# A change to a kernel

A Trainium2 kernel in Tile for eight cores. Each change is traced through the code before it is run; then its result is given, and at the end why.

## The inputs

From the reference program:

~~~python
kernel_name = 'mk_seq_preln_d1_jaxref_r4_d8db09'
~~~

The reference program's inputs, by name, type and shape, before any split over the cores:

~~~text
L0_attn_x: bfloat16 [8, 1024, 512]
L0_attn_W_to_kv: bfloat16 [128, 512]
L0_attn_W_compress: bfloat16 [64, 128]
L0_attn_ln_gamma: bfloat16 [64]
L0_attn_ln_beta: bfloat16 [64]
L0_attn_W_q_comp: bfloat16 [64, 64]
L0_attn_W_kv_comp: bfloat16 [128, 64]
L0_attn_W_comp2lat: bfloat16 [128, 64]
L0_attn_W_out_res: bfloat16 [512, 128]
L0_attn_b_out_res: bfloat16 [512]
L0_ffn_W1: bfloat16 [2048, 512]
L0_ffn_W2: bfloat16 [512, 2048]
L0_ffn_W3: bfloat16 [2048, 512]
~~~

## The kernel

This version passes the check below. Parts that the changes do not touch are left out, as marked.

~~~python
import math
import ml_dtypes
import numpy as np
import concourse.bass as bass
from concourse import mybir
BF = mybir.dt.bfloat16
F32 = mybir.dt.float32
ALU = mybir.AluOpType
ACTF = mybir.ActivationFunctionType
AX = mybir.AxisListType
T, D, H, C = 1024, 512, 2048, 64
NT = T // 128
FILL_END = 22.0
PR = {}
NB = {}
CHUNKS = [(0, 1), (2, 3), (4, 5), (6,), (7,)]
NC = len(CHUNKS)
COF = {i: (c, a) for c, g in enumerate(CHUNKS) for a, i in enumerate(g)}
CW = 256
WINO = (1, 2)
KEEP = ("DVE", "POOL")
SLIP, GRACE = 0.5, 0.1
PRE = 0.6
GROUPS = [(0, 1), (2, 3), (4, 5, 6, 7)]
def input_shard_spec():
    eight = ("core_a", "core_b", "hbm")
    return {
        "L0_attn_x": (eight, None, None),
        "L0_ffn_W1": (eight, None),
        "L0_ffn_W3": (eight, None),
        "L0_ffn_W2": (eight, None),
    }
def _hadamard(n):
    h = np.ones((1, 1), np.float32)
    while h.shape[0] < n:
        h = np.block([[h, h], [h, -h]])
    return h
def _consts():
    ident = np.eye(128, dtype=np.float32)
    t = np.arange(128)
    mask = np.where(t[None, :] <= t[:, None], 0.0, -1e30).astype(np.float32)
    had = _hadamard(128)
    dsum = np.tile(np.eye(64, dtype=np.float32), (2, 2))
# ... lines 44 to 49 left out
    pq = pk / 8.0
    c = np.concatenate([ident, pk, pq, dsum, mask, had, -had], 1)
    inv = 1.0 / 10000.0 ** (np.arange(0, C, 2, dtype=np.float32) / C)
    fr = np.arange(T, dtype=np.float32)[:, None] * inv[None, :].astype(np.float32)
    cos = np.concatenate([np.cos(fr), np.cos(fr)], 1).T
    sin = np.concatenate([np.sin(fr), np.sin(fr)], 1).T
    tab = np.concatenate([cos, sin], 0)
    return c.astype(ml_dtypes.bfloat16), tab.astype(ml_dtypes.bfloat16)
class Plan:
    SLOTS = {"mm": 5, "tr": 2}
    LAT = 0.2
    TICK, PHASE = 3.4133, 1.743
    def __init__(self, filler):
        self.ops = []
        self.avail = {}
        self.filler = filler
        self.cols = {}
        self.mode = {}
    def at(self, key, t):
        self.avail[key] = t
    def op(self, eng, dur, fn, deps=(), out=None, prio=0.0, alloc=None, free=(), after=(), af=None):
        self.ops.append(
            dict(eng=eng, dur=dur, fn=fn, deps=list(deps) + list(after), out=out, prio=prio, alloc=alloc, free=list(free), n=len(self.ops), af=af)
        )
    def rate(self, k):
        for q in range(k + 1):
            if q not in self.mode:
                hot = self.cols.get(q - 1, 0) >= 3060
                self.mode[q] = (2 if self.mode.get(q - 1, 0) else 1) if hot else 0
        return (1200.0, 2400.0, 1950.0)[self.mode[k]]
    def stream(self, t, cols):
        while cols > 1e-6:
            k = int((t + self.PHASE + 1e-9) / self.TICK)
            room = (k + 1) * self.TICK - self.PHASE - t
            r = self.rate(k)
            c = min(cols, r * room)
            self.cols[k] = self.cols.get(k, 0) + c
            t += c / r
            cols -= c
            if c == r * room:
                t += 1e-6
        return t
    CRIT = 6.5
    def run(self):
        self.cols, self.mode = {}, {}
        first = self.go([o for o in self.ops if o["prio"] <= self.CRIT and o["out"] != "W2g"], {})
        ideal = {}
        for o in first:
            if o["out"] != "fill" and o["eng"] in KEEP:
                ideal.setdefault(o["eng"], []).append((o["t"], o["end"], o["out"]))
        self.cols, self.mode = {}, {}
        return self.go(self.ops, ideal)
    def go(self, ops, ideal):
        ready, eng_t = dict(self.avail), {"PE": 0.45}
        slots = {k: [0.0] * v for k, v in self.SLOTS.items()}
# ... lines 105 to 166 left out
def kernel(tc, ins, outs):
# ... lines 168 to 170 left out
    V, S, G, PE = nc.vector, nc.scalar, nc.gpsimd, nc.tensor
# ... lines 172 to 175 left out
    with ExitStack() as es:
        cst = es.enter_context(tc.sbuf_pool(name="cst", bufs=1))
        wk = es.enter_context(tc.sbuf_pool(name="wk", bufs=2))
# ... lines 179 to 181 left out
        WP = [cst.tile([128, 8, 2, 4, 128], BF, name=f"WP{b}") for b in range(2)]
        W2g = cst.tile([128, 8, 16, 64], BF, name="W2g")
        evd = [nc.dram_tensor(f"evd{i}", [8, 128, 512], BF) for i in range(5)]
        ev = list(evd) + [cst.tile([128, 8, 512], BF, name=f"ev{i}") for i in range(5, NT - 1)]
        ev += [cst.tile([128, 8, 256], BF, name=f"ev{NT - 1 + i}") for i in range(2)]
# ... lines 187 to 193 left out
        def mm(shape, name):
            return mmp.tile(shape, F32, name=name, tag="mm")
        def tr(shape, name):
            return trp.tile(shape, BF, name=name, tag="tr")
        zt = cst.tile([128, 128], BF, name="zt")
        V.memset(zt[:], 0.0)
        fil = filp.tile([128, 128], F32, name="fil")
        def filler(n):
            for _ in range(n):
                PE.matmul(fil[:], lhsT=zt[:], rhs=zt[:], start=True, stop=True)
        wtk = cst.tile([128, 512], BF, name="wtk")
        cs = cst.tile([128, 896], BF, name="cs")
        ident, pk, pq, dsum = (cs[0 : (128, 64, 64, 128)[z], 128 * z : 128 * z + 128] for z in range(4))
        mask, had, nhad = (cs[:, 128 * z : 128 * z + 128] for z in range(4, 7))
        wcp = cst.tile([64, 128], BF, name="wcp")
        gam = cst.tile([64, 1], BF, name="gam")
        GB = cst.tile([64, 65], BF, name="GB")
        xa = cst.tile([128, 4, 512], BF, name="xa")
        xb = cst.tile([128, 4, 512], BF, name="xb")
        xr = x[0].rearrange("(i p) d -> p i d", p=128)
        xt = [xa[:, i, :] for i in range(4)] + [xb[:, i, :] for i in range(4)]
        w13 = cst.tile([128, 2, 2, 512], BF, name="w13", tag="hA")
        wq = cst.tile([64, 64], BF, name="wq")
        wkv = cst.tile([64, 2, 64], BF, name="wkv")
        tab = cst.tile([128, T], BF, name="tab")
        w2 = cst.tile([64, 2048], BF, name="w2", tag="hC")
        wo = cst.tile([128, 4, 128], BF, name="wo")
        wcl = cst.tile([128, 64], BF, name="wcl")
        Gaug = cst.tile([65, 512], BF, name="Gaug")
        WN = ("L0_ffn_W1", "L0_ffn_W3")
# ... lines 224 to 246 left out
        dume = cst.tile([128, 1], F32, name="dume")
        S.activation(out=dume[:], in_=zt[:, 0:1], func=ACTF.Exp)
        pw = cst.tile([128, 8], F32, name="pw")
        V.memset(pw[:], -0.5)
        AT = cst.tile([128, 4, 65], BF, name="AT")
        V.memset(AT[:], 1.0)
        Waug = cst.tile([65, 321], BF, name="Waug")
        V.memset(Waug[:, 320:321], 0.0)
        V.memset(Waug[64:65, 320:321], 1.0)
        chn = [cst.tile([128, len(g), 65], BF, name=f"chn{gi}") for gi, g in enumerate(GROUPS)]
        for t in chn:
            V.memset(t[:, :, 64:65], 1.0)
        PL = Plan(filler)
        A = PL.at
# ... lines 261 to 266 left out
        XK = ["x0", "x1", "x2", "x2", "x4", "x4", "x6", "x6"]
        tl = {}
        def dve(n, mode=1):
            return 0.07 + n / mode * 0.00104
        def act(n):
            return 0.05 + n * 0.00084
        def pe(n):
            return n / 2400.0
        wm = cst.tile([128, 6], F32, name="wm")
        wmv = cst.tile([128, 2], F32, name="wmv")
        wtc = cst.tile([128, 512], BF, name="wtc")
        wcst = cst.tile([128, 6], F32, name="wcst")
        wcmv = cst.tile([128, 2], F32, name="wcmv")
        wcc = cst.tile([128, 64], BF, name="wcc")
        def f():
            V.bn_stats(out=wm[:], in_=wtk[:])
            V.bn_aggr(out=wmv[:], in_=wm[:])
            V.tensor_scalar(out=wtc[:], in0=wtk[:], scalar1=wmv[:, 0:1], scalar2=None, op0=ALU.subtract)
        op("DVE", 1.2, f, ["wtk"], "wtc", 0)
        def f():
            tl["wcT"] = tr([128, 64], "wcT")
            PE.transpose(tl["wcT"][:], wcp[:], cs[0:64, 0:64])
        op("PE", pe(64), f, ["wcp", "id"], "wcT", 0, alloc=("tr", "wcT"))
        def f():
            V.bn_stats(out=wcst[:], in_=tl["wcT"][:])
            V.bn_aggr(out=wcmv[:], in_=wcst[:])
            V.tensor_scalar(out=wcc[:], in0=tl["wcT"][:], scalar1=wcmv[:, 0:1], scalar2=None, op0=ALU.subtract)
        op("DVE", 0.55, f, ["wcT"], "wcc", 0, free=["wcT"])
        def f():
            tl["aps"] = mm([128, 4, 64], "aps")
            for k in range(4):
                PE.matmul(tl["aps"][:, k, :], lhsT=wtc[:, k * 128:(k + 1) * 128], rhs=wcc[:], start=True, stop=True)
# ... lines 299 to 301 left out
        wTb = cst.tile([128, 2, 2, 4, 128], BF, name="wTb", tag="hB")
        for b in range(2):
            for n in range(2):
                def f(b=b, n=n):
                    t = tl["tpw", b, n] = mmp.tile([128, 4, 128], BF, name="tpw", tag="mm")
                    for k in range(4):
                        PE.transpose(t[:, k, :], w13[:, n, b, k * 128:(k + 1) * 128], ident)
                op("PE", pe(512), f, [f"w13_{b}{n}", "id"], ("tpw", b, n), 1 + b, after=W1_AFTER if b else [], alloc=("mm", ("tpw", b, n)))
                def f(b=b, n=n):
                    (S.copy if n or b else V.tensor_copy)(out=wTb[:, b, n], in_=tl["tpw", b, n][:])
# ... lines 312 to 315 left out
            def f(b=b):
                inc = cc.remote_dma_broadcast_einops(
                    WP[b][:], wTb[:, b], remote_sem=cc.sems[b], repeat="R p n k h -> S p R n k h"
                )
                cc.wait_inc(cc.sems[b], inc, acquire=[WP[b][:]])
            op("POOL", 0.1, f, [("wT", b, 0), ("wT", b, 1)], ("bct", b), 0)
            op("BC", 5.83, lambda: None, [("bct", b)], ("WP", b), 0)
        gamf = cst.tile([64, 1], F32, name="gamf")
        wts = cst.tile([64, 320], BF, name="wts")
        op("POOL", 0.18, lambda: G.tensor_scalar(out=gamf[:], in0=gam[:], scalar1=8.0, scalar2=None, op0=ALU.mult), ["gam"], "gamf", 0)
        op("DVE", 0.15, lambda: V.tensor_scalar(out=GB[:, 0:64], in0=cs[0:64, 0:64], scalar1=gamf[:], scalar2=None, op0=ALU.mult), ["gamf", "GBb", "id"], "GB", 3)
        def f():
            wtp = tl["wtp"] = mm([64, 320], "wtp")
            PE.matmul(wtp[:, 0:128], lhsT=wq[:], rhs=pq, start=True, stop=True)
            PE.matmul(wtp[:, 128:256], lhsT=wkv[:, 0, :], rhs=pk, start=True, stop=True)
            PE.matmul(wtp[:, 256:320], lhsT=wkv[:, 1, :], rhs=cs[0:64, 0:64], start=True, stop=True)
        op("PE", pe(320), f, ["wqkv", "cs"], "wtp", 3, alloc=("mm", "wtp"))
        op("ACT", act(320), lambda: S.copy(out=wts[:], in_=tl["wtp"][:]), ["wtp"], "wts", 3, free=["wtp"])
        def f():
            tl["wap"] = mm([65, 320], "wap")
            PE.matmul(tl["wap"][:], lhsT=GB[:], rhs=wts[:], start=True, stop=True)
        op("PE", pe(320), f, ["GB", "wts"], "wap", 3, alloc=("mm", "wap"))
        op("ACT", act(320), lambda: S.copy(out=Waug[:, 0:320], in_=tl["wap"][:]), ["wap"], "Waug", 3, free=["wap"])
        sq = cst.tile([128, NT], F32, name="sq")
        xmv = cst.tile([128, 2, 2], F32, name="xmv")
        qr = [cst.tile([128, 128 * len(g)], BF, name=f"qr{gi}") for gi, g in enumerate(GROUPS)]
        kr = cst.tile([128, T], BF, name="kr")
        va = cst.tile([128, NT, 65], BF, name="va")
        VT_AFTER = {1: [("qr", 0)], 2: [("xn", 1)]}
        def front(gi, pr):
# ... lines 346 to 349 left out
            tsl = slice(i0 * 128, i0 * 128 + w)
            c0k = ("c0", gi)
            for a, i in enumerate(g):
                def f(i=i):
                    t = tl["tp", i] = tr([128, 4, 128], "tp")
                    for k in range(4):
                        PE.transpose(t[:, k, :], xt[i][:, k * 128:(k + 1) * 128], ident)
                op("PE", pe(512), f, [XK[i], "id"], ("tp", i), pr, after=[("xn", 0)] if i >= 5 else [], alloc=("tr", ("tp", i)))
                def f(i=i):
                    tl["xT", i] = wk.tile([128, 4, 128], BF, name="xT", bufs=3)
                    (V.tensor_copy)(out=tl["xT", i][:], in_=tl["tp", i][:])
                op("DVE", dve(512, 2), f, [("tp", i)], ("xT", i), pr, free=[("tp", i)])
                def f(i=i):
                    junk = wk.tile([128, 512], BF, name="junk", tag="xn")
                    S.activation(out=junk[:], in_=xt[i], func=ACTF.Square, accum_out=sq[:, i:i + 1])
                if gi:
                    op("ACT", 0.62, f, [XK[i]], ("sq", i), pr + 0.5, after=[("x1", 1)] if i >= 4 else [])
                else:
                    def f(i=i):
                        st = wk.tile([128, 6], F32, name="st")
                        V.bn_stats(out=st[:], in_=xt[i])
                        V.bn_aggr(out=xmv[:, i, :], in_=st[:])
                    op("DVE", 0.7, f, [XK[i]], ("sq", i), pr + 0.5)
                def f(i=i, a=a):
                    if a == 0:
                        tl[c0k] = mm([128, n, 65], "c0")
                    for k in range(4):
                        PE.matmul(tl[c0k][:, a, :], lhsT=tl["xT", i][:, k, :], rhs=AT[:, k, :], start=(k == 0), stop=(k == 3))
                op("PE", pe(260), f, [("xT", i), "AT"] + ([(c0k, a - 1)] if a else []), (c0k, a), pr, alloc=("mm", c0k) if a == 0 else None)
            cq = wk.tile([128, n, 64], F32, name=f"cq{n}", bufs=1)
            c0s = wk.tile([128, n, 65], F32, name=f"c0s{n}", bufs=1)
            v0 = wk.tile([128, n], F32, name=f"v0{n}")
            nm2 = wk.tile([128, n], F32, name=f"nm2{n}")
            vd = wk.tile([128, n], F32, name=f"vd{n}")
            ve = wk.tile([128, n], F32, name=f"ve{n}")
            vt = wk.tile([128, n], F32, name=f"vt{n}")
            rr = wk.tile([128, n], F32, name=f"rr{n}")
            chT = cst.tile([65, w], BF, name=f"chT{gi}")
            if gi == 0:
                op("DVE", 0.07, lambda: V.tensor_scalar(out=ve[:], in0=xmv[:, :, 1], scalar1=64e-5, scalar2=64e-10, op0=ALU.mult, op1=ALU.add), [("sq", i) for i in g], ("ve", gi), pr)
                def f():
                    V.tensor_copy(out=c0s[:], in_=tl[c0k][:])
                    V.tensor_tensor(out=cq[:], in0=c0s[:, :, 0:64], in1=c0s[:, :, 0:64], op=ALU.mult)
                    V.tensor_reduce(out=v0[:], in_=cq[:], axis=AX.X, op=ALU.add)
                    V.tensor_tensor(out=vt[:], in0=ve[:], in1=v0[:], op=ALU.add)
                op("DVE", 0.44 + 3 * dve(64 * n), f, [(c0k, n - 1), ("ve", gi)], ("vt", gi), pr, free=[c0k])
            else:
                op("ACT", act(65 * n), lambda: S.copy(out=c0s[:], in_=tl[c0k][:]), [(c0k, n - 1)], ("c0s", gi), pr, free=[c0k])
                def f():
                    V.scalar_tensor_tensor(out=nm2[:], in0=c0s[:, :, 64], scalar=-1.0 / (512.0 * 512.0), in1=c0s[:, :, 64], op0=ALU.mult, op1=ALU.mult)
                    V.scalar_tensor_tensor(out=vd[:], in0=sq[:, i0:i0 + n], scalar=1.0 / 512, in1=nm2[:], op0=ALU.mult, op1=ALU.add)
                    V.tensor_scalar(out=ve[:], in0=vd[:], scalar1=64e-5, scalar2=64e-10, op0=ALU.mult, op1=ALU.add)
                op("DVE", 0.4, f, [("c0s", gi)] + [("sq", i) for i in g], ("ve", gi), pr, after=VT_AFTER[gi])
                op("DVE", dve(64 * n), lambda: V.tensor_tensor(out=cq[:], in0=c0s[:, :, 0:64], in1=c0s[:, :, 0:64], op=ALU.mult), [("c0s", gi)], ("cq", gi), pr, after=VT_AFTER[gi])
                def f():
                    V.tensor_reduce(out=v0[:], in_=cq[:], axis=AX.X, op=ALU.add)
                    V.tensor_tensor(out=vt[:], in0=ve[:], in1=v0[:], op=ALU.add)
                op("DVE", 0.13 + dve(64 * n), f, [("cq", gi), ("ve", gi)], ("vt", gi), pr)
            op("POOL", 0.35 + 0.16 * n, lambda: G.tensor_tensor(out=rr[:], in0=vt[:], in1=pw[:, 0:n], op=ALU.pow), [("vt", gi)], ("rr", gi), pr)
            op("DVE", dve(64 * n), lambda: V.tensor_tensor(out=chn[gi][:, :, 0:64], in0=c0s[:, :, 0:64], in1=rr[:].unsqueeze(2).broadcast_to([128, n, 64]), op=ALU.mult), [("rr", gi)], ("chn", gi), pr)
            def f():
                ct = tl["ct", gi] = tr([65, w], "ct")
                for a in range(n):
                    PE.transpose(ct[:, a * 128:(a + 1) * 128], chn[gi][:, a, :], ident)
            op("PE", pe(w), f, [("chn", gi)], ("ct", gi), pr, alloc=("tr", ("ct", gi)))
            op("ACT" if gi == 2 else "DVE", act(w) if gi == 2 else dve(w, 2), lambda: (S.copy if gi == 2 else V.tensor_copy)(out=chT[:], in_=tl["ct", gi][:]), [("ct", gi)], ("chT", gi), pr, free=[("ct", gi)])
            for nm, off in (("k", 128), ("q", 0)):
                def f(nm=nm, off=off):
                    tl[nm, gi] = mm([128, w], nm + "ps")
                    PE.matmul(tl[nm, gi][:], lhsT=Waug[:, off:off + 128], rhs=chT[:], start=True, stop=True)
                op("PE", pe(w), f, [("chT", gi), "Waug"], (nm, gi), pr, alloc=("mm", (nm, gi)))
                dst = qr[gi] if nm == "q" else wk.tile([128, w], BF, name=f"ksb{n}", bufs=1)
                def f(nm=nm, dst=dst):
                    V.tensor_tensor(out=dst[:], in0=tl[nm, gi][:], in1=tab[:, tsl], op=ALU.mult)
                op("DVE", dve(w), f, [(nm, gi), "tab0" if gi == 0 else "tab1"], (nm + "r", gi) if nm == "q" else "ksb%d" % gi, pr, free=[(nm, gi)])
                if nm == "k":
                    def f(dst=dst):
                        tl["kp2", gi] = mm([128, w], "kp2")
                        PE.matmul(tl["kp2", gi][:], lhsT=dsum, rhs=dst[:], start=True, stop=True)
                    op("PE", pe(w), f, ["ksb%d" % gi], ("kp2", gi), pr, alloc=("mm", ("kp2", gi)))
                    op("ACT", act(w), lambda: S.copy(out=kr[:, tsl], in_=tl["kp2", gi][:]), [("kp2", gi)], ("kr", gi), pr, free=[("kp2", gi)])
            def f():
                tl["vp", gi] = mm([128, n, 65], "vp")
                for a in range(n):
                    PE.matmul(tl["vp", gi][:, a, :], lhsT=chT[:, a * 128:(a + 1) * 128], rhs=Waug[:, 256:321], start=True, stop=True)
            op("PE", pe(65 * n), f, [("chT", gi), "Waug"], ("vp", gi), pr + 0.2, alloc=("mm", ("vp", gi)))
            op("ACT", act(65 * n), lambda: S.copy(out=va[:, i0:i0 + n, :], in_=tl["vp", gi][:]), [("vp", gi)], ("va", gi), pr + 0.2, free=[("vp", gi)])
        P = [cst.tile([128, (i + 1) * 128], BF, name=f"P{i}") for i in range(NT)]
        rl = [cst.tile([128, 1], F32, name=f"rl{i}") for i in range(NT)]
        GI = [0, 0, 1, 1, 2, 2, 2, 2]
        def scores(i, pr, after=()):
# ... lines 441 to 445 left out
            nm = wk.tile([128, 2], F32, name="nm", bufs=4)
            l = wk.tile([128, 2], F32, name="l", bufs=4)
            mt = wk.tile([128, 1], F32, name="mt")
            for bi, (b, e) in enumerate(blocks):
                def f(bi=bi, b=b, e=e):
                    ps = tl["sps", i, bi] = mm([128, 512], "sps")
                    last = e == n
                    PE.matmul(ps[:, 0:e - b], lhsT=qr[gi][:, a * 128:(a + 1) * 128], rhs=kr[:, b:e], start=True, stop=not last)
                    if last:
                        PE.matmul(ps[:, e - b - 128:e - b], lhsT=ident, rhs=mask, start=False, stop=True)
                op("PE", pe(e - b + 128), f, [("qr", gi), "cs"] + [("kr", g) for g in range(gi + 1)], ("sps", i, bi), pr, after=after, alloc=("mm", ("sps", i, bi)))
                op("DVE", dve(e - b), lambda bi=bi, b=b, e=e: V.tensor_reduce(out=nm[:, bi:bi + 1], in_=tl["sps", i, bi][:, 0:e - b], axis=AX.X, op=ALU.max, negate=True), [("sps", i, bi)], ("nm", i, bi), pr)
            mk = [("nm", i, 0)]
            m = nm[:, 0:1]
            if nb == 2:
                op("DVE", 0.07, lambda: V.tensor_tensor(out=mt[:], in0=nm[:, 0:1], in1=nm[:, 1:2], op=ALU.min), [("nm", i, 0), ("nm", i, 1)], ("nm", i), pr)
                m, mk = mt[:], [("nm", i)]
            for bi, (b, e) in enumerate(blocks):
                op("ACT", 0.24 + 0.00083 * (e - b), lambda bi=bi, b=b, e=e: S.activation(out=P[i][:, b:e], in_=tl["sps", i, bi][:, 0:e - b], func=ACTF.Exp, bias=m, accum_out=l[:, bi:bi + 1]), mk, ("P", i, bi), pr, free=[("sps", i, bi)])
            def f():
                if nb == 2:
                    ls = wk.tile([128, 1], F32, name="ls")
                    V.tensor_tensor(out=ls[:], in0=l[:, 0:1], in1=l[:, 1:2], op=ALU.add)
                    V.reciprocal(out=rl[i][:], in_=ls[:])
                else:
                    V.reciprocal(out=rl[i][:], in_=l[:, 0:1])
            op("DVE", 0.08 * nb, f, [("P", i, bi) for bi in range(nb)], ("rl", i), pr if i < 2 else pr + 0.3)
            if i < 2:
                op("DVE", 0.07 + n * 0.0003, lambda: V.tensor_scalar(out=P[i][:], in0=P[i][:], scalar1=rl[i][:], scalar2=None, op0=ALU.mult), [("rl", i)], ("Pn", i), pr)
        x1 = [cst.tile([128, 512], BF, name=f"x1_{i}") for i in range(NT)]
        xnT = [cst.tile([128, 4, 128 * len(g)], BF, name=f"xnT{c}") for c, g in enumerate(CHUNKS)]
        def attend(i, pr, after=()):
            n = i + 1
            def f():
                pt = tl["pt", i] = tr([128, n, 128], "pt")
                for j in range(n):
                    PE.transpose(pt[:, j, :], P[i][:, j * 128:(j + 1) * 128], ident)
            op("PE", pe(128 * n), f, [("Pn", i)] if i < 2 else [("P", i, bi) for bi in range((n + 3) // 4)], ("pt", i), pr, after=after, alloc=("tr", ("pt", i)))
            def f():
                tl["PT", i] = wk.tile([128, 8, 128], BF, name="PT")
                (S.copy if i >= 2 else V.tensor_copy)(out=tl["PT", i][:, 0:n, :], in_=tl["pt", i][:])
            op("ACT" if i >= 2 else "DVE", act(128 * n) if i >= 2 else dve(128 * n, 2), f, [("pt", i)], ("PT", i), pr, free=[("pt", i)])
            def f():
                tl["op", i] = mm([65, 128], "op")
                for j in range(n):
                    PE.matmul(tl["op", i][:], lhsT=va[:, j, :], rhs=tl["PT", i][:, j, :], start=(j == 0), stop=(j == i))
            op("PE", pe(128 * n), f, [("PT", i)] + [("va", g) for g in range(GI[i] + 1)], ("op", i), pr, alloc=("mm", ("op", i)))
            def f():
                tl["oT", i] = wk.tile([65, 128], BF, name="oT")
                S.copy(out=tl["oT", i][:], in_=tl["op", i][:])
            op("ACT", act(128), f, [("op", i)], ("oT", i), pr, free=[("op", i)])
            if i < 2:
                def f():
                    tl["gpo", i] = mm([128, 512], "gpo")
                    PE.matmul(tl["gpo", i][:], lhsT=ident, rhs=xt[i], start=True, stop=False)
                op("PE", pe(512), f, [XK[i], "id"], ("gpx", i), pr, after=[("pt", i)], alloc=("mm", ("gpo", i)))
            def f():
                if i >= 2:
                    tl["gpo", i] = mm([128, 512], "gpo")
                PE.matmul(tl["gpo", i][:], lhsT=tl["oT", i][:], rhs=Gaug[:], start=i >= 2, stop=True)
            op("PE", pe(512), f, [("oT", i), "Gaug"] + ([("gpx", i)] if i < 2 else []), ("gpo", i), pr, alloc=("mm", ("gpo", i)) if i >= 2 else None)
            mv = wk.tile([128, 2], F32, name="mv", bufs=3)
            rs = wk.tile([128, 1], F32, name="rs", bufs=3)
            vv = wk.tile([128, 1], F32, name="vv", bufs=3)
            if i < 2:
                op("ACT", act(512), lambda: S.copy(out=x1[i][:], in_=tl["gpo", i][:]), [("bn", i)], ("x1", i), pr + 0.1)
            else:
                op("DVE", 0.66, lambda: V.scalar_tensor_tensor(out=x1[i][:], in0=tl["gpo", i][:], scalar=rl[i][:], in1=xt[i], op0=ALU.mult, op1=ALU.add), [("gpo", i), ("rl", i)], ("x1", i), pr, free=[("gpo", i)])
            st = wk.tile([128, 6], F32, name="st")
            op("DVE", 0.6, lambda: V.bn_stats(out=st[:], in_=tl["gpo", i][:] if i < 2 else x1[i][:]), [("gpo", i) if i < 2 else ("x1", i)], ("bn", i), pr)
            def f():
                V.bn_aggr(out=mv[:], in_=st[:])
                V.tensor_scalar(out=vv[:], in0=mv[:, 1:2], scalar1=1e-5, scalar2=None, op0=ALU.add)
            op("DVE", 0.27, f, [("bn", i)], ("vv", i), pr)
            op("POOL", 0.5, lambda: G.tensor_tensor(out=rs[:], in0=vv[:], in1=pw[:, 0:1], op=ALU.pow), [("vv", i)], ("rs", i), pr)
            def f():
                tl["xn", i] = wk.tile([128, 512], BF, name="xn", tag="xn")
                (G if i >= 2 else V).tensor_scalar(out=tl["xn", i][:], in0=x1[i][:], scalar1=mv[:, 0:1], scalar2=rs[:], op0=ALU.subtract, op1=ALU.mult)
            if i >= 2:
                op("POOL", 2.05, f, [("rs", i)], ("xn", i), pr)
            else:
                op("DVE", 0.33, f, [("rs", i), ("x1", i)], ("xn", i), pr, free=[("gpo", i)])
            def f():
                t = tl["tpx", i] = tr([128, 4, 128], "tpx")
                for k in range(4):
                    PE.transpose(t[:, k, :], tl["xn", i][:, k * 128:(k + 1) * 128], ident)
            op("PE", pe(512), f, [("xn", i)], ("tpx", i), pr, alloc=("tr", ("tpx", i)))
            op("ACT", act(512), lambda: S.copy(out=xnT[COF[i][0]][:, :, COF[i][1] * 128:(COF[i][1] + 1) * 128], in_=tl["tpx", i][:]), [("tpx", i)], ("xnT", i), pr, free=[("tpx", i)])
        def gprep(pr):
            woT = cst.tile([128, 512], BF, name="woT")
            def f():
                tl["wop"] = tr([128, 512], "wop")
                for a in range(4):
                    PE.transpose(tl["wop"][:, a * 128:(a + 1) * 128], wo[:, a, :], ident)
            op("PE", pe(512), f, ["wo", "id"], "wop", pr, alloc=("tr", "wop"))
            op("ACT", act(512), lambda: S.copy(out=woT[:], in_=tl["wop"][:]), ["wop"], "woT", pr, free=["wop"])
            def f():
                tl["gp"] = mm([64, 512], "gp")
                PE.matmul(tl["gp"][:], lhsT=wcl[:], rhs=wtk[:], start=True, stop=False)
                PE.matmul(tl["gp"][:], lhsT=wcl[:], rhs=woT[:], start=False, stop=True)
            op("PE", pe(1024), f, ["woT", "wcl", "wtk"], "gp", pr, alloc=("mm", "gp"))
            op("ACT", act(512), lambda: S.copy(out=Gaug[0:64, :], in_=tl["gp"][:]), ["gp"], "Gaug", pr, free=["gp"])
        def w2prep(pr):
            w2T = cst.tile([128, 16, 64], BF, name="w2T")
            bf0 = cst.tile([128, 16, 64], F32, name="bf0", tag="hD")
            bf1 = cst.tile([128, 16, 64], F32, name="bf1", tag="hC")
            w2f = cst.tile([128, 16, 64], BF, name="w2f")
            for b in range(2):
                def f(b=b):
                    t = tl["tp2", b] = mmp.tile([128, 8, 64], BF, name="tp2", tag="mm")
                    for a in range(8):
                        PE.transpose(t[:, a, :], w2[:, (8 * b + a) * 128:(8 * b + a + 1) * 128], cs[0:64, 0:64])
                op("PE", pe(512), f, ["w2", "cs"], ("tp2", b), pr, alloc=("mm", ("tp2", b)))
                op("ACT", act(512), lambda b=b: S.copy(out=w2T[:, 8 * b:8 * b + 8, :], in_=tl["tp2", b][:]), [("tp2", b)], ("w2T", b), pr, free=[("tp2", b)])
            for q in range(2):
                for o in range(2):
                    def f(q=q, o=o):
                        if o == 0:
                            tl["hp", q] = mm([128, 2, 4, 64], "hp")
                        oq = 2 * q + o
                        for a in range(4):
                            sgn = bin(oq & a).count("1") % 2
                            PE.matmul(tl["hp", q][:, o], lhsT=nhad if sgn else had, rhs=w2T[:, 4 * a:4 * a + 4, :], start=(a == 0), stop=(a == 3))
                    op("PE", pe(1024), f, [("w2T", 0), ("w2T", 1)] + ([("hp", q, 0)] if o else []), ("hp", q, o), pr, alloc=("mm", ("hp", q)) if o == 0 else None)
            def pairs(t, st):
                return t.rearrange("p (a b c) d -> p a b (c d)", b=2, c=st)
            for q in range(2):
                op("ACT", act(512), lambda q=q: S.copy(out=bf0[:, 8 * q:8 * q + 8, :], in_=tl["hp", q][:].rearrange("p o a d -> p (o a) d")), [("hp", q, 1)], ("bf0", q), pr, free=[("hp", q)])
            for s_, st in enumerate((2, 1)):
                for z, o2 in enumerate((ALU.add, ALU.subtract)):
                    for q in range(2):
                        def f(s_=s_, st=st, z=z, o2=o2, q=q):
                            hs = slice(8 * q, 8 * q + 8)
                            sv = pairs((bf1 if s_ else bf0)[:, hs, :], st)
                            i0, i1 = sv[:, :, 0, :], sv[:, :, 1, :]
                            dv = pairs((bf1 if s_ == 0 else w2f)[:, hs, :], st)
                            G.tensor_tensor(out=dv[:, :, z, :], in0=i0, in1=i1, op=o2)
                        dk = [("bf0", q)] if s_ == 0 else [("bfs", 0, y, q) for y in range(2)]
                        op("POOL", 0.7, f, dk, ("bfs", s_, z, q), pr + 40)
            def f():
                inc = cc.remote_dma_broadcast_einops(W2g[:], w2f[:], remote_sem=cc.sems[2], repeat="R p k h -> S p R k h")
                cc.wait_inc(cc.sems[2], inc, acquire=[W2g[:]])
            op("POOL", 0.1, f, [("bfs", 1, q, hf) for q in range(2) for hf in range(2)], ("bct", 2), pr + 40)
            op("BC", 5.83, lambda: None, [("bct", 2)], "W2g", 0)
        hidt = [[cst.tile([128, 8, 128 * len(g)], BF, name=f"hid{c}_{z}", tag="h" + "ABCD"[2 * (c % 2) + z]) for z in range(2)] for c, g in enumerate(CHUNKS)]
        hid = [[hidt[c][h % 2][:, h // 2, :] for h in range(16)] for c in range(NC)]
        HORD = [2 * r for r in range(8)] + [2 * r + 1 for r in range(8)]
        def ffn1(c, pr):
            g = CHUNKS[c]
            cw = 128 * len(g)
            for z, h in enumerate(HORD):
                r, b = h // 2, h % 2
                split = c == 0 and z < 4
                for a in range(2 if split else 1):
                    ts = slice(a * 128, a * 128 + 128) if split else slice(0, cw)
                    w = ts.stop - ts.start
                    def f(h=h, r=r, b=b, a=a, ts=ts):
                        if a == 0:
                            tl["gu", c, h] = mm([128, 2, cw], "gu")
                        for n in range(2):
                            for k in range(4):
                                PE.matmul(tl["gu", c, h][:, n, ts], lhsT=WP[b][:, r, n, k, :], rhs=xnT[c][:, k, ts], start=(k == 0), stop=(k == 3))
                    xd = [("xnT", g[a])] if split else [("xnT", i) for i in g]
                    op("PE", pe(8 * w), f, [("WP", b)] + xd + ([("gu", c, h, 0)] if a else []), ("gu", c, h, 0) if split and a == 0 else ("gu", c, h), pr + 0.1 * z, alloc=("mm", ("gu", c, h)) if a == 0 else None)
                if c == 0:
                    def f(h=h):
                        tl["sg", c, h] = wk.tile([128, cw], F32, name="th", tag="sg", bufs=3)
                        S.activation(out=tl["sg", c, h][:], in_=tl["gu", c, h][:, 0, :], func=ACTF.Tanh, scale=0.5)
                    op("ACT", act(cw), f, [("gu", c, h)], ("sg", c, h), pr + 0.1 * z)
                    def f(h=h):
                        tl["uh", c, h] = wk.tile([128, cw], BF, name="uh", bufs=3)
                        S.mul(out=tl["uh", c, h][:], in_=tl["gu", c, h][:, 1, :], mul=0.5)
                    op("ACT", act(cw), f, [("sg", c, h)], ("uh", c, h), pr + 0.1 * z)
                    def f(h=h):
                        tl["sb", c, h] = wk.tile([128, cw], BF, name="sb", bufs=3)
                        V.scalar_tensor_tensor(out=tl["sb", c, h][:], in0=tl["sg", c, h][:], scalar=1.0, in1=tl["gu", c, h][:, 0, :], op0=ALU.add, op1=ALU.mult)
                    op("DVE", dve(cw), f, [("sg", c, h)], ("sb", c, h), pr + 0.1 * z, after=[("uh", c, h)], free=[("gu", c, h)])
                    op("DVE", dve(cw, 2), lambda h=h: V.tensor_tensor(out=hid[c][h], in0=tl["sb", c, h][:], in1=tl["uh", c, h][:], op=ALU.mult), [("sb", c, h), ("uh", c, h)], ("hid", c, h), pr + 0.1 * z)
                    continue
                def f(h=h):
                    tl["sg", c, h] = wk.tile([128, cw], BF, name="sg", tag="sg", bufs=3)
                    S.activation(out=tl["sg", c, h][:], in_=tl["gu", c, h][:, 0, :], func=ACTF.Silu)
                dp = [("P", i, bi) for i in range(NT) for bi in range((i + 4) // 4)]
                op("ACT", act(cw), f, [("gu", c, h)], ("sg", c, h), pr + 0.1 * z, after=dp, af="silu")
                op("DVE", dve(cw), lambda h=h: V.tensor_tensor(out=hid[c][h], in0=tl["sg", c, h][:], in1=tl["gu", c, h][:, 1, :], op=ALU.mult), [("sg", c, h)], ("hid", c, h), pr + 0.1 * z, free=[("gu", c, h)])
        def send(i, e, d0, d1, pr):
            w = d1 - d0
            def f():
                tl["y", e] = wk.tile([128, w], BF, name="y", bufs=2)
                V.scalar_tensor_tensor(out=tl["y", e][:], in0=tl["ops", e][:], scalar=1.0 / math.sqrt(H), in1=x1[i][:, d0:d1], op0=ALU.mult, op1=ALU.add)
            op("DVE", dve(w), f, [("ops", e, 3)], ("y", e), pr, free=[("ops", e)])
            send_y(i, e, d0, d1, pr, [("y", e)])
        def send_y(i, e, d0, d1, pr, deps):
            def f():
                inc = cc.remote_dma_broadcast_einops(ev[e][:, :, :], tl["y", e][:], remote_sem=cc.sems[3 + e], repeat="R p f -> S R p f" if e < len(evd) else "R p f -> S p R f")
                cc.wait_inc(cc.sems[3 + e], inc, acquire=[ev[e][:, :, :]])
                ov = out[:, i * 128:(i + 1) * 128, d0:d1]
                nc.sync.dma_start(out=ov if e < len(evd) else ov.rearrange("r p f -> p r f"), in_=ev[e][:, :, :])
            op("POOL", 0.1, f, deps, ("sent", e), pr)
        def ffn2(c, pr):
            for a, i in enumerate(CHUNKS[c]):
                parts = [(i, 0, 512)] if i < NT - 1 else [(NT - 1, 0, 256), (NT, 256, 512)]
                for e, d0, d1 in parts:
                    w = d1 - d0
                    for z in range(4):
                        def f(z=z, a=a, e=e, d0=d0, d1=d1):
                            if z == 0:
                                tl["ops", e] = mm([128, d1 - d0], "ops")
                            for n in range(4 * z, 4 * z + 4):
                                h = HORD[n]
                                PE.matmul(tl["ops", e][:], lhsT=hid[c][h][:, a * 128:(a + 1) * 128], rhs=W2g[:, d0 // 64:d1 // 64, h, :], start=(n == 0), stop=(n == 15))
                        op("PE", pe(4 * w), f, ["W2g"] + [("hid", c, HORD[n]) for n in range(4 * z + 4)] + ([("ops", e, z - 1)] if z else []), ("ops", e, z), pr + e + 0.1 * z, alloc=("mm", ("ops", e)) if z == 0 else None)
                    send(i, e, d0, d1, pr + e)
        W2v = W2g[:].rearrange("p R (k two) d -> p R two k d", two=2)
        Tt = [cst.tile([128, 8, 256], BF, name=f"T{k}") for k in range(4)]
        Tv = [t[:].rearrange("p k (R d) -> p R k d", d=64) for t in Tt]
        def w2blk(half, dh, r):
            return W2v[:, 4 * dh + r, half]
        def tprep(pr):
            for r in range(4):
                for k, (i0, i1) in enumerate((
                    (w2blk(0, 1, r), w2blk(0, 0, r)),
                    (w2blk(1, 1, r), Tv[0][:, r]),
                    (w2blk(1, 1, r), w2blk(0, 1, r)),
                    (w2blk(1, 0, r), Tv[1][:, r]),
                )):
                    dk = {1: [("T", 0, r)], 3: [("T", 1, r)]}.get(k, [])
                    op("POOL", 1.22, lambda i0=i0, i1=i1, k=k, r=r: G.tensor_tensor(out=Tv[k][:, r], in0=i0, in1=i1, op=ALU.subtract), ["W2g"] + dk, ("T", k, r), pr)
        def ffn2w(c, pr):
            ia, ib = CHUNKS[c]
            scale = 1.0 / math.sqrt(H)
            A = [[hidt[c][half][:, :, a * 128:(a + 1) * 128] for half in range(2)] for a in range(2)]
            ev_, od = [("hid", c, h) for h in range(0, 16, 2)], [("hid", c, h) for h in range(1, 16, 2)]
            Sg = [cst.tile([128, 8, 128], BF, name=f"S{c}_{k}", tag=f"S{k}") for k in range(4)]
            tk = [[("T", k, r) for r in range(4)] for k in range(4)]
            def b(half, dh):
                return lambda k: W2g[:, 4 * dh:4 * dh + 4, 2 * k + half, :]
            def t(n):
                return lambda k: Tt[n][:, k, :]
            def pre(n, i0, i1, o2, deps):
                op("DVE", PRE, lambda: V.tensor_tensor(out=Sg[n][:], in0=i0, in1=i1, op=o2), deps, ("S", c, n), pr)
# ... lines 687 to 690 left out
            def prod(m, lhs, rhs, deps):
                def f():
                    tl["M", c, m] = mm([128, 256], "M")
                    for k in range(8):
                        PE.matmul(tl["M", c, m][:], lhsT=lhs[:, k, :], rhs=rhs(k), start=(k == 0), stop=(k == 7))
                op("PE", pe(2048), f, ["W2g"] + deps, ("M", c, m), pr + 0.1 * m, alloc=("mm", ("M", c, m)))
# ... lines 697 to 703 left out
            F = {nm: cst.tile([128, 256], F32, name=f"{nm}_{c}", tag=nm) for nm in ("M1s", "M5s", "U2", "U3", "P11", "Ua", "P12", "P21", "Ub")}
            for m in (1, 5):
                op("ACT", act(256), lambda m=m: S.mul(out=F[f"M{m}s"][:], in_=tl["M", c, m][:], mul=scale), [("M", c, m)], (f"M{m}s", c), pr, free=[("M", c, m)])
            def dadd(m, out, other, key, deps):
                op("DVE", dve(256), lambda: V.scalar_tensor_tensor(out=out(), in0=tl["M", c, m][:], scalar=scale, in1=F[other][:], op0=ALU.mult, op1=ALU.add), [("M", c, m)] + deps, key, pr, free=[("M", c, m)])
            def padd(out, i0, i1, key, deps):
                op("POOL", 0.66, lambda: G.tensor_tensor(out=out(), in0=i0[:], in1=i1, op=ALU.add), deps, key, pr)
            def yo(a, dh):
                def g():
                    i = (ia, ib)[a]
                    if ("y", i) not in tl:
                        tl["y", i] = wk.tile([128, 512], BF, name="y", bufs=2)
                    return tl["y", i][:, 256 * dh:256 * dh + 256]
                return g
            def fo(nm):
                return lambda: F[nm][:]
            xs = [[x1[i][:, 256 * dh:256 * dh + 256] for dh in range(2)] for i in (ia, ib)]
# ... lines 721 to 746 left out
        def hz(c, z):
            return [("hid", c, HORD[z])]
# ... lines 749 to 761 left out
        ET = mybir.EngineType
# ... lines 763 to 766 left out
~~~

## The check

Each version is built for the chip and then run in the instruction-level simulator with its race detector on. The run must end, and the outputs must be finite and agree with the reference within bounds. A version can fail by a data race, a semaphore race, a deadlock, NaN or inf, wrong values, a read of memory that it has not written, or a refusal by the build. The simulator fills memory that was never written with NaN and refuses most reads of bytes that still belong to an earlier tile. Tile gives a tile its slot at its first write; tiles of one tag take their slots in the order in which the code first writes them, while other ready work may be reordered; a deadlock over slots is found when the kernel is built. The race detector takes semaphore waits and drains, with what follows from them, as order. Queue order serves between TensorE's matmuls and transposes, except in the row-tile case below; on another engine it does not order a compute instruction's write after an earlier compute instruction's read, whatever the distance. It also counts as data races, when nothing orders them, two engines on one PSUM bank and 32-partition quadrant, reads included; two matmuls from different row tiles of one tiling mode into one bank and quadrant; and two Pool instructions in which different Q7 cores both read or both write the same 16 partitions, the cores being counted from each operand's start partition. A wait on an engine's compute instruction covers its earlier compute instructions. Most reads of SBUF or PSUM bytes last written under another tensor's name are refused, padding included.

## Change 1, to the kernel above

~~~diff
--- before.py
+++ after.py
@@ -11,8 +11,8 @@
 T, D, H, C = 1024, 512, 2048, 64
 NT = T // 128
 FILL_END = 22.0
-PR = {}
-NB = {}
+PR = {('sb', 0, 5): 94.0, ('sq', 4): 12.5, ('sps', 3, 0): 28, (('c0', 2), 0): 22, ('nm', 4): 19, ('sps', 4, 0): 27, 'wts': 3, ('rl', 6): -3.7, ('gu', 0, 1): 95.8, ('sb', 0, 7): 91.1, ('sg', 0, 13): 129.4, ('vp', 2): 44.2, ('gu', 0, 2, 0): 70.1, ('xT', 2): 112, ('P', 5, 0): 30, ('bfs', 0, 0, 1): 61, ('rr', 1): 4, ('pt', 2): 62, ('T', 1, 1): 230, ('pt', 0): -5, ('bf0', 0): 19, ('hid', 0, 13): 76.4, ('tp', 4): 84, ('rl', 2): 20.3, ('cq', 1): -5, ('P', 6, 1): 26, ('chT', 2): 4, ('hid', 0, 8): 250.4, ('uh', 0, 14): 95.7, ('sb', 0, 9): 231.2, ('vv', 3): 121, ('x1', 0): 0.1, ('rr', 0): 10, ('P', 4, 0): 9, ('gu', 1, 2): 113.1, ('y', 1): 118, ('P', 1, 0): -1, ('cq', 2): 19, ('sb', 0, 0): 110.0, ('sb', 0, 1): 85.8, ('gpo', 3): 41, ('kr', 2): 114, ('chn', 1): 8, ('rl', 0): 4, ('sg', 0, 6): 105.3, ('PT', 3): -4, ('xnT', 0): 8, 'wop': 10, ('k', 0): -10, ('T', 3, 0): 230, ('xn', 2): 0, ('hid', 0, 5): 101.0, ('bct', 1): 20, ('xnT', 1): 7.5, ('sps', 5, 0): 0, ('bfs', 1, 0, 0): 49, ('x1', 3): 116, ('chT', 1): 35, ('hid', 0, 1): 170.8, (('c0', 2), 1): 10, ('PT', 1): 103.5, ('sq', 6): 15.5, ('rl', 1): 134, ('P', 5, 1): 1, ('bfs', 1, 1, 1): 51, ('tpx', 2): 130, ('sg', 0, 9): 81.2, ('oT', 3): 226, ('rl', 4): 114.3, ('xnT', 3): 4, ('hid', 0, 0): 72.0, ('uh', 0, 12): 161.6, ('bn', 1): 35.5, ('gu', 0, 0): 98.0, ('kp2', 1): 25, ('w2T', 0): -26, ('sps', 4, 1): -11, ('bfs', 0, 1, 0): 52, ('op', 2): 60, ('sb', 0, 4): 70.2, ('bfs', 0, 1, 1): 36, ('nm', 6): 126, ('tp', 2): -2, ('P', 3, 0): -7, ('T', 2, 0): 203, ('c0s', 2): 42, ('kp2', 2): 10, ('sq', 7): 34.5, ('tpx', 1): 40.5, ('P', 2, 0): 122, ('x1', 2): 25, ('sg', 0, 0): 128.0, ('bfs', 1, 0, 1): 67, ('sps', 5, 1): -35, ('vv', 2): -45, ('hid', 0, 12): 100.6, ('ops', 0, 0): 108.0, ('ops', 1, 2): 103.2, ('gu', 0, 6, 0): 102.3, ('sps', 6, 1): 24, ('rs', 0): 75, ('chT', 0): 85, ('sg', 0, 14): 187.7, ('tp', 7): 24, ('T', 0, 1): 230, ('wT', 1, 1): 97, ('sb', 0, 12): 100.6, ('hp', 0, 1): 39, ('ops', 0, 2): 207.2, ('nm', 5, 1): -3, ('nm', 6, 0): 21, ('T', 1, 0): 140, ('PT', 2): 28, ('hid', 0, 11): 111.3, ('T', 2, 2): 225, ('uh', 0, 4): 98.2, ('bf0', 1): -1, ('gu', 0, 14): 98.7, ('uh', 0, 0): 195.0, ('rl', 3): 125.3, ('P', 7, 1): 57, ('wT', 0, 0): 12, ('uh', 0, 11): 94.3, ('xn', 3): 131, 'gp': -8, ('uh', 0, 15): 86.5, ('gu', 0, 4): 95.2, 'woT': 36, ('c0s', 1): 7, 'Gaug': 84, ('xT', 7): 44, ('Pn', 1): -6, ('va', 1): 15.2, ('bn', 0): 15, ('sb', 0, 11): 113.3, ('T', 0, 0): 230, ('ct', 1): 15, ('xT', 4): 2, ('bn', 3): 61, ('hid', 0, 4): 160.2, ('nm', 0, 0): -26, ('sg', 0, 7): 199.1, ('uh', 0, 8): 88.4, ('sq', 5): 27.5, ('uh', 0, 3): 100.9, ('gu', 0, 15): 106.5, ('hp', 1, 1): 39, ('oT', 1): 5.5, ('gu', 0, 4, 0): 70.2, ('gu', 0, 13): 101.4, ('hid', 0, 3): 232.9, ('sb', 0, 3): 98.9, ('op', 0): -25, ('kp2', 0): 13, ('gu', 0, 3): 95.9, ('uh', 0, 1): 75.8, ('wT', 1, 0): 32, ('sg', 0, 5): 99.0, ('xnT', 2): 132, ('sg', 0, 10): 200.5, ('P', 0, 0): 8, ('xn', 0): 107, ('bct', 0): -2, ('xn', 1): 15.5, (('c0', 1), 0): 15, ('uh', 0, 6): 110.3, ('sg', 0, 1): 95.8, ('T', 2, 3): 203, ('vt', 0): 2, ('vp', 0): -4.8, ('ops', 0, 3): 100.3, ('sb', 0, 15): 71.5, ('chn', 0): 30, ('va', 0): 12.2, ('xT', 3): 12, ('chn', 2): 32, ('tpx', 3): 31, ('ct', 2): 14, ('nm', 1, 0): 6, ('ops', 1, 1): 109.1, ('tpw', 1, 0): -8, ('hid', 0, 14): 72.7, ('nm', 5): 55, ('gu', 0, 0, 0): 98.0, ('ops', 1, 0): 109.0, ('uh', 0, 7): 99.1, ('hid', 0, 15): 201.5, 'GB': 1, ('bn', 2): 35, ('bfs', 0, 0, 0): 51, 'wtp': -2, ('bct', 2): 54, ('sg', 0, 15): 99.5, ('T', 2, 1): 205, ('uh', 0, 9): 105.2, ('sq', 2): 8.5, ('gu', 0, 8): 95.4, ('nm', 5, 0): 27, 'wap': 33, ('tp2', 0): 4, ('T', 0, 2): 300, ('sent', 0): 210, ('nm', 3, 0): -37, ('ct', 0): -30, ('sb', 0, 2): 98.1, ('rs', 2): 32, ('nm', 7): 127, ('sg', 0, 3): 98.9, ('gu', 1, 0): 130.0}
+NB = {('sg', 0, 15): 44.99, ('gu', 0, 2, 0): 21.35, ('nm', 7): 52.73, ('nm', 4): 37.27, ('P', 6, 0): 46.85, ('rl', 7): 51.14, ('sps', 3, 0): 21.38, ('sb', 0, 10): 31.4, ('T', 0, 3): 54.09, ('nm', 2, 0): 21.73, ('rs', 1): 18.86, ('T', 0, 2): 47.79, ('xnT', 3): 46.86, ('T', 2, 1): 43.44, ('gu', 0, 5): 33.49, ('gu', 0, 0, 0): 21.11, ('hid', 0, 4): 36.09, ('sg', 0, 10): 29.92, ('uh', 0, 12): 31.66, ('bct', 1): 15.04, ('k', 2): 29.47, ('rl', 5): 49.67, ('bfs', 1, 1, 1): 28.42, ('ve', 1): 11.08, ('uh', 0, 10): 33.19, ('uh', 0, 3): 34.45, ('q', 1): 18.77, ('gu', 0, 12): 29.51, ('ops', 1, 3): 52.07, ('sb', 0, 9): 40.42, ('hid', 0, 12): 40.23, ('x1', 2): 31.9, ('gu', 0, 14): 32.8, ('ops', 1, 2): 50.84, ('sps', 7, 1): 49.85, ('oT', 3): 37.36, ('hid', 0, 0): 28.84, ('uh', 0, 15): 46.39, ('uh', 0, 5): 36.85, ('sq', 7): 20.81, ('vp', 0): 13.08, ('nm', 3, 0): 22.4, ('T', 2, 2): 51.75, ('sb', 0, 6): 26.51, (('c0', 2), 1): 20.03, ('sg', 0, 2): 25.08, ('bct', 0): 10.73, ('T', 3, 2): 54.28, ('c0s', 1): 10.16, ('vv', 1): 18.27, ('gu', 0, 15): 26.04, ('sg', 0, 12): 31.06, ('gu', 1, 4): 54.79, ('gu', 1, 2): 48.1, ('sg', 0, 0): 29.57, ('sq', 5): 18.92, ('rs', 3): 41.93, ('vp', 2): 27.97, ('sent', 0): 51.27, ('T', 0, 0): 39.03, ('gpx', 1): 14.26, ('nm', 6, 0): 46.19, ('Pn', 1): 13.84, ('ops', 1, 1): 46.9, ('hid', 0, 7): 40.39, ('va', 0): 13.68, ('sq', 2): 10.24, ('gu', 0, 4, 0): 20.39, ('uh', 0, 2): 25.54, ('uh', 0, 13): 41.94, ('P', 6, 1): 49.62, ('sq', 3): 8.67, ('hid', 0, 15): 48.3, ('sb', 0, 15): 47.39, 'GB': 8.36, ('hid', 0, 9): 44.01, ('hid', 0, 5): 38.69, ('bct', 2): 30.48, ('sg', 0, 13): 41.17, ('P', 7, 0): 53.1, ('sg', 0, 3): 30.2, ('T', 1, 0): 48.18, ('sq', 4): 19.28, ('P', 5, 0): 44.88, ('oT', 2): 30.67, ('bfs', 1, 1, 0): 24.56, ('P', 4, 1): 37.82, 'wop': 6.7, ('sg', 0, 9): 39.23, ('rl', 3): 25.76, ('tp2', 0): 11.35, ('rl', 4): 39.13, ('T', 3, 0): 55.77, ('sps', 6, 1): 45.35, ('hid', 0, 6): 30.0, ('hid', 0, 8): 27.46, ('nm', 4, 0): 36.79, ('tp', 7): 19.43, ('sb', 0, 8): 27.14, ('P', 5, 1): 43.07, ('kr', 1): 19.61}
 CHUNKS = [(0, 1), (2, 3), (4, 5), (6,), (7,)]
 NC = len(CHUNKS)
 COF = {i: (c, a) for c, g in enumerate(CHUNKS) for a, i in enumerate(g)}
~~~

### Trace

1. The diff has one hunk, with two lines replaced.
   - `PR = {}` becomes a dict of priorities keyed by op outputs such as `('tp', 4): 84`, `('hid', 0, 8): 250.4`, `'GB': 1`.
   - `NB = {}` becomes a dict of times keyed the same way, such as `('c0s', 1): 10.16` and `('P', 7, 0): 53.1`.
   - No operand, shape, tag, bank, semaphore or DMA line changes. What can move is the order in which the `fn` closures are called.

2. The use of `PR` and `NB` lies in the omitted lines of `Plan.go`. The names and magnitudes fit a priority override and an earliest start in microseconds. The verdict therefore concerns a new emission order.

3. Does a new order break data dependence? Producers name their outputs and consumers list them: `op("PE", ..., [("xT", i), "AT"] + ([(c0k, a - 1)] if a else []), ...)`. Neither dict alters `deps`. The `tl[...]` lookups follow the same keys: `("tp", i)` precedes `("xT", i)`, and `("gu", c, h)` precedes `sg`, `uh` and `sb`. This holds as long as the planner honours `deps`.

4. Can accumulation groups be disturbed? `c0` is chained by `a - 1`, `hp` by `("hp", q, 0)`, `ops` by `z - 1`, `gpo` by `gpx`. Matmuls of one group keep their order. Groups in one tile, such as `gu[:, n, ts]`, run one after another inside a closure. For the split closures of `gu`, `a = 1` writes disjoint columns after `a = 0` has finished its sums. TensorE completes matmuls in program order, so, with the groups of one tile closed in turn, no partial sum is open in a bank when another start clears that bank's bits.

5. PSUM slots: `SLOTS = {"mm": 5, "tr": 2}`, with `alloc` and `free` on the ops. These lists are unchanged, so the planner still counts them. SBUF rings in `wk` are not in `alloc` and need separate tests.

6. `xT` has three slots, and `c0` of group 2 consumes 4, 5, 6, 7 in order. Could 5, 6 and 7 all be written before 4, given `('tp', 4): 84` against `('tp', 7): 24`? Tiles 5 to 7 carry `after=[("xn", 0)] if i >= 5`, while tile 4 has no such gate, and `('tp', 7)` also has NB 19.43. Tile 4 has a long earlier window, and `('xT', 4): 2` makes its copy urgent. The inversion is unlikely on the printed lines.

7. `c0s2` and `cq2` have one slot each, shared by groups 0 and 1. If `c0s` of group 1 were first, group 0 would wait on `chn` 1, whose `cq` comes after `qr` 0: a cycle. `('c0s', 1)` has NB 10.16 and `('cq', 1)` waits on `VT_AFTER[1] = [("qr", 0)]`. `('Pn', 1)` is bounded at 13.84; the chain back through exp, scores, `k`, `chT`, `ct`, `chn` and `rr` suggests group 0's statistics near 9 to 10, before 10.16. The bound delays the risky op rather than advancing it.

8. `sg`, `uh` and `sb` have three slots each for chunk 0. The `hid` priorities spread from 72 to 250, so a late `hid` holds `sb` and `uh`. The real read in `uh` is only `gu[:, 1, :]`; `sb` reads `sg` and `gu`; `hid` reads `sb` and `uh`. A cycle needs several ring orders inverted at once, while at most five `gu` tiles live. `deps` put `uh` after `sg`, and `after=[("uh", c, h)]` puts `sb` after `uh`. No concrete inversion is established.

9. `l` and `nm` have four slots, `mt` two. Late `rl` bounds are 39.13 (4), 49.67 (5), 51.14 (7). Tiles 4 to 7 live together fill exactly four `l` slots, with `('rl', 3)` bounded at 25.76. This fits.

10. Shared tags hA to hD: `hid0` starts after `tpw` and `bct` 1 (NB 15.04), its bounds beginning at 27.46. `bf1` and `bf0` end with `bfs` near 28 to 30, before `hid1`, whose `gu` has a bound of 48.1. `hid2` reuses hA after `ops` 1 (bound 52.07) and gu chunk 1 (54.79). The tag order stays hA: `w13`, hid0, hid2, hid4.

11. Races: synchronisation is generated after the new order from each access, and broadcasts keep `cc.wait_inc(..., acquire=...)` inside the same closure. Values do not change with order.

12. Forecast: a pass is likelier. The riskiest access is the reordered first write of the one-slot `c0s2`, held by NB 10.16. The residual risk is a slot deadlock at build through the unseen planner.

Verdict before the run: it passes the check (chance of passing: 77 in 100).

### Result

The version deadlocked.

~~~text
concourse.bass_interp.DeadlockException: Deadlock detected!
Tile uh_855 (needed by I-856, InstActivation from kernel.py::617) is waiting for a slot of tag 'uh' (without tag= or offset=, a tile's tag is its name) of pool 'wk' (bufs=3); all of that tag's slots are held by uh_768, uh_805, uh_831.
If the tiles on a line above must be live at the same time, raise bufs= for their tag or give some of them another tag.
Core 0, ins I-860, InstTensorScalarPtr from kernel.py::621 deadlocked waiting for instruction I-856, InstActivation from kernel.py::617 to complete in instruction I-860
Core 0, ins I-870, InstTensorTensor from kernel.py::423 deadlocked waiting for instruction I-860, InstTensorScalarPtr from kernel.py::621 to start in instruction I-870
Core 0, ins I-880, InstTensorCopy from kernel.py::436 deadlocked waiting for instruction I-856, InstActivation from kernel.py::617 to start in instruction I-880
Core 0, ins I-883, InstTensorCopy from kernel.py::486 deadlocked waiting for instruction I-880, InstTensorCopy from kernel.py::436 to start in instruction I-883
Core 0, ins I-884, InstReciprocal from kernel.py::471 deadlocked waiting for instruction I-870, InstTensorTensor from kernel.py::423 to start in instruction I-884
Core 0, ins I-885, InstTensorTensor from kernel.py::623 deadlocked waiting for instruction I-860, InstTensorScalarPtr from kernel.py::621 to complete in instruction I-885
Core 0, ins I-885, InstTensorTensor from kernel.py::623 deadlocked waiting for instruction I-856, InstActivation from kernel.py::617 to complete in instruction I-885
Core 0, ins I-885, InstTensorTensor from kernel.py::623 deadlocked waiting for instruction I-884, InstReciprocal from kernel.py::471 to start in instruction I-885
Core 0, ins I-894, InstTensorTensor from kernel.py::623 deadlocked waiting for instruction I-885, InstTensorTensor from kernel.py::623 to start in instruction I-894
Core 0, ins I-896, InstMatmult from kernel.py::491 deadlocked w
~~~

## Trying a fix

Step 8 names the ring but calls an inversion unestablished. I-856 wants a fourth `uh`; `uh_768`, `uh_805`, `uh_831` hold all three slots. I-860, an `sb`, waits for I-856. I-885, a `hid` product, waits for both, and I-894, another, stands behind it on VectorE. The three releasing products therefore come later in that queue: likely those held back by `PR` entries such as `('hid', 0, 8): 250.4` or `NB` entries such as `('hid', 0, 4): 36.09`. `sb` lives until the same product, so it has the same fault, and late `uh` entries such as `('uh', 0, 0): 195.0` stretch `sg`. The message is cut after I-896. A repair can bound the open chains of chunk 0 by the slots. Gating the first matmul does so before a PSUM slot is taken.

~~~diff
--- before.py
+++ after.py
@@ -607,16 +607,18 @@
                                 PE.matmul(tl["gu", c, h][:, n, ts], lhsT=WP[b][:, r, n, k, :], rhs=xnT[c][:, k, ts], start=(k == 0), stop=(k == 3))
                     xd = [("xnT", g[a])] if split else [("xnT", i) for i in g]
+                    if c == 0 and z >= 4:
+                        xd = xd + [("hid", c, HORD[z - 4])]
                     op("PE", pe(8 * w), f, [("WP", b)] + xd + ([("gu", c, h, 0)] if a else []), ("gu", c, h, 0) if split and a == 0 else ("gu", c, h), pr + 0.1 * z, alloc=("mm", ("gu", c, h)) if a == 0 else None)
                 if c == 0:
                     def f(h=h):
-                        tl["sg", c, h] = wk.tile([128, cw], F32, name="th", tag="sg", bufs=3)
+                        tl["sg", c, h] = wk.tile([128, cw], F32, name="th", tag="sg", bufs=4)
                         S.activation(out=tl["sg", c, h][:], in_=tl["gu", c, h][:, 0, :], func=ACTF.Tanh, scale=0.5)
                     op("ACT", act(cw), f, [("gu", c, h)], ("sg", c, h), pr + 0.1 * z)
                     def f(h=h):
-                        tl["uh", c, h] = wk.tile([128, cw], BF, name="uh", bufs=3)
+                        tl["uh", c, h] = wk.tile([128, cw], BF, name="uh", bufs=4)
                         S.mul(out=tl["uh", c, h][:], in_=tl["gu", c, h][:, 1, :], mul=0.5)
                     op("ACT", act(cw), f, [("sg", c, h)], ("uh", c, h), pr + 0.1 * z)
                     def f(h=h):
-                        tl["sb", c, h] = wk.tile([128, cw], BF, name="sb", bufs=3)
+                        tl["sb", c, h] = wk.tile([128, cw], BF, name="sb", bufs=4)
                         V.scalar_tensor_tensor(out=tl["sb", c, h][:], in0=tl["sg", c, h][:], scalar=1.0, in1=tl["gu", c, h][:, 0, :], op0=ALU.add, op1=ALU.mult)
                     op("DVE", dve(cw), f, [("sg", c, h)], ("sb", c, h), pr + 0.1 * z, after=[("uh", c, h)], free=[("gu", c, h)])
@@ -624,5 +626,5 @@
                     continue
                 def f(h=h):
-                    tl["sg", c, h] = wk.tile([128, cw], BF, name="sg", tag="sg", bufs=3)
+                    tl["sg", c, h] = wk.tile([128, cw], BF, name="sg", tag="sg", bufs=4)
                     S.activation(out=tl["sg", c, h][:], in_=tl["gu", c, h][:, 0, :], func=ACTF.Silu)
                 dp = [("P", i, bi) for i in range(NT) for bi in range((i + 4) // 4)]
~~~

Chain `z` of chunk 0 now starts after the product of chain `z - 4`, so at most four chains are open, one per remainder of `z` by 4, and four slots hold their `sg`, `uh` and `sb`. The slots add 1024 + 512 + 512 = 2048 bytes per partition, which likely fits. The gate moves later ops in the plan, so another ring, `PT`, `xn` or chunk 1's `sg`, may show a fault that the first one hid. Chance of passing: 66 in 100.

The patched version passed the check.

The run confirms that bounding chunk 0 and the extra slots together remove the deadlock; neither half ran alone, and the patched version was not run on a chip. It cures the fault. The gate also holds back matmuls, though `uh` is written later, so the plan gives up that overlap. Chunks 1 to 4 share tag `sg` ungated, so four chains do not bound that ring. `PT`, `xT` and `xn` stay uncounted. The parts on `PR` and `NB` guess at left-out lines.

## Why change 1 failed

A tile ring deadlocks when every release of a slot waits, through data or an in-order queue, for the instruction that needs the slot. Here I-856 on ScalarE needs a slot of `uh` and I-860 on VectorE waits for I-856. The products that would release a slot likely stand behind I-860 on VectorE, as I-894 does; the cut message does not name them as the readers of the held tiles. The order in which the planner calls the `fn` closures decides this. `SLOTS = {"mm": 5, "tr": 2}` does not count `uh`, and `deps` tie the ops of one `h` only. The printed `op` calls give `sb`, `uh` and `hid` of one `h` the same `pr + 0.1 * z`, and the empty `PR` and `NB` held nothing that could part them.

On a chip. The build stops while the instructions are being ordered, so no program exists and nothing reaches a chip.

The trace in hindsight. Step 8 went wrong. It met the right ring and saw that "a late `hid` holds `sb` and `uh`", then closed with "at most five `gu` tiles live" and "several ring orders inverted at once".

Both reasons fail. `gu` is freed by the `sb` op, `free=[("gu", c, h)]`, not by `hid`, so five `gu` slots do not bound live `uh` tiles. One ring suffices: the message names slots of `uh` alone. The diff sets `('hid', 0, 3): 232.9` beside `('sb', 0, 3): 98.9`, and `('uh', 0, 12): 31.66` in `NB` beside `('hid', 0, 12): 40.23`.

Step 5 promised separate ring tests; step 8 did not count this one, and no step tested the `PT` and `xn` rings. Steps 6, 7, 9 and 10 rest on the assumed meaning of `NB`. Under that meaning steps 7, 9 and 10 still misuse it: an earliest start delays an op and promises no time by which an op is done or a slot is released. So neither step 7's time for group 0's statistics nor step 9's "This fits" follows. Step 12 named `c0s2` as the riskiest access, but the ring that failed was `uh`.

To carry over. When a change reorders a planner's ops, check every ring the planner does not count: find the op that really releases each slot, and whether it can come to wait, through data or any in-order queue, for the op that needs the next slot.
